# Rebalancing of the x split, h split and transpose issue order across the Pool, Vector, Scalar and Sync streams

A Trainium2 kernel in raw Bass, reviewed for correctness before it was run.

## The reference

~~~python
import numpy as np
import jax
import jax.numpy as jnp
def _softmax(x, axis=-1):
    return jax.nn.softmax(x, axis=axis)
def _gelu(x):
    return jax.nn.gelu(x, approximate=True)
def _silu(x):
    return jax.nn.silu(x)
def _sigmoid(x):
    return jax.nn.sigmoid(x)
def _layernorm(x, axis=-1, eps=1e-05):
    m = jnp.mean(x, axis=axis, keepdims=True)
    v = jnp.var(x, axis=axis, keepdims=True)
    return (x - m) / jnp.sqrt(v + eps)
def _scatter_add(tgt, idx, src, axis=0):
    return tgt.at[idx].add(src)
def _segment_sum(src, seg, n):
    return jax.ops.segment_sum(src, seg, n)
kernel_name = 'mk_cond_seq_d1_seqx_r2_edf132'
def setup_inputs(seed: int=0):
    np.random.seed(seed)
    _w = jnp.asarray
    def _rec_inputs():
        import jax
        import jax.numpy as jnp
        _rk = jax.random.key(seed)
        x = 7.22e-05 + 1 * jax.random.normal(jax.random.fold_in(_rk, 1), (16, 512, 512), jnp.float32)
        _lenS = 512 - jax.random.randint(jax.random.fold_in(_rk, 7), (16,), 0, max(1, 512 // 4) + 1, jnp.int32)
        _lenS2 = 512 - jax.random.randint(jax.random.fold_in(_rk, 8), (16,), 0, max(1, 512 // 4) + 1, jnp.int32)
        cond_2048 = 0.00782532 + 1.00527 * jax.random.normal(jax.random.fold_in(_rk, 11), (16, 1024), jnp.float32)
        _validS = jnp.arange(512)[None, :] < _lenS[:, None]
        _validS2 = jnp.arange(512)[None, :] < _lenS2[:, None]
        _causal = jnp.tril(jnp.ones((512, 512), dtype=bool))
        mask_BxSx1_fk1 = jnp.where(jnp.ones((16, 512, 1), dtype=bool), 1.0, 0.0).astype(jnp.float32)
        return (x, cond_2048, mask_BxSx1_fk1)
    x, cond_2048, mask_BxSx1_fk1 = _rec_inputs()
    def _L0_cond_setup():
        import jax, jax.numpy as jnp
        import numpy as np
        B, T, D, H, TE = (4, 1024, 512, 8, 1024)
        EPS = 1e-05
        def _ln(x, w, b):
            m = jnp.mean(x, axis=-1, keepdims=True)
            v = jnp.mean((x - m) ** 2, axis=-1, keepdims=True)
            return (x - m) * jax.lax.rsqrt(v + EPS) * w + b
        key = jax.random.key(seed)
        ks = jax.random.split(key, 16)
        s = 0.02
        inp = {'x': jax.random.normal(ks[0], (B, T, D), jnp.float32), 'emb': jax.random.normal(ks[1], (B, TE), jnp.float32), 'src_mask': (jax.random.uniform(ks[2], (B, T, 1)) > 0.2).astype(jnp.float32), 'num_head': H, 'ln_w': jnp.ones((D,), jnp.float32), 'ln_b': jnp.zeros((D,), jnp.float32), 'Wq': jax.random.normal(ks[3], (D, D), jnp.float32) * s, 'bq': jnp.zeros((D,), jnp.float32), 'Wk': jax.random.normal(ks[4], (D, D), jnp.float32) * s, 'bk': jnp.zeros((D,), jnp.float32), 'Wv': jax.random.normal(ks[5], (D, D), jnp.float32) * s, 'bv': jnp.zeros((D,), jnp.float32), 'W_emb': jax.random.normal(ks[6], (TE, 2 * D), jnp.float32) * s, 'b_emb': jnp.zeros((2 * D,), jnp.float32), 'ln2_w': jnp.ones((D,), jnp.float32), 'ln2_b': jnp.zeros((D,), jnp.float32), 'W_out': jax.random.normal(ks[7], (D, D), jnp.float32) * s, 'b_out': jnp.zeros((D,), jnp.float32)}
        return inp
    _L0_cond_all = _L0_cond_setup()
    _L0_cond_in = {k: v for k, v in _L0_cond_all.items() if k in ('ln_w', 'ln_b', 'Wq', 'bq', 'Wk', 'bk', 'Wv', 'bv', 'W_emb', 'b_emb', 'ln2_w', 'ln2_b', 'W_out', 'b_out')}
    del _L0_cond_all
    return {'x': x, 'cond_2048': cond_2048, 'mask_BxSx1_fk1': mask_BxSx1_fk1, 'L0_cond_ln_w': _L0_cond_in['ln_w'], 'L0_cond_ln_b': _L0_cond_in['ln_b'], 'L0_cond_Wq': _L0_cond_in['Wq'], 'L0_cond_bq': _L0_cond_in['bq'], 'L0_cond_Wk': _L0_cond_in['Wk'], 'L0_cond_bk': _L0_cond_in['bk'], 'L0_cond_Wv': _L0_cond_in['Wv'], 'L0_cond_bv': _L0_cond_in['bv'], 'L0_cond_W_emb': _L0_cond_in['W_emb'], 'L0_cond_b_emb': _L0_cond_in['b_emb'], 'L0_cond_ln2_w': _L0_cond_in['ln2_w'], 'L0_cond_ln2_b': _L0_cond_in['ln2_b'], 'L0_cond_W_out': _L0_cond_in['W_out'], 'L0_cond_b_out': _L0_cond_in['b_out']}
def reference(x, cond_2048, mask_BxSx1_fk1, L0_cond_ln_w, L0_cond_ln_b, L0_cond_Wq, L0_cond_bq, L0_cond_Wk, L0_cond_bk, L0_cond_Wv, L0_cond_bv, L0_cond_W_emb, L0_cond_b_emb, L0_cond_ln2_w, L0_cond_ln2_b, L0_cond_W_out, L0_cond_b_out):
    import jax
    import jax.numpy as jnp
    def _L0_cond_ref(x, emb, src_mask, num_head, ln_w, ln_b, Wq, bq, Wk, bk, Wv, bv, W_emb, b_emb, ln2_w, ln2_b, W_out, b_out):
        import jax, jax.numpy as jnp
        import numpy as np
        B, T, D, H, TE = (4, 1024, 512, 8, 1024)
        EPS = 1e-05
        def _ln(x, w, b):
            m = jnp.mean(x, axis=-1, keepdims=True)
            v = jnp.mean((x - m) ** 2, axis=-1, keepdims=True)
            return (x - m) * jax.lax.rsqrt(v + EPS) * w + b
        b, t, d = x.shape
        h = num_head
        dh = d // h
        xn = _ln(x, ln_w, ln_b)
        q = xn @ Wq + bq
        k = xn @ Wk + bk + (1.0 - src_mask) * -1000000.0
        q = jax.nn.softmax(q.reshape(b, t, h, dh), axis=-1)
        k = jax.nn.softmax(k.reshape(b, t, h, dh), axis=1)
        v = ((xn @ Wv + bv) * src_mask).reshape(b, t, h, dh)
        att = jnp.einsum('bnhd,bnhl->bhdl', k, v)
        y = jnp.einsum('bnhd,bhdl->bnhl', q, att).reshape(b, t, d)
        emb_out = (jax.nn.silu(emb) @ W_emb + b_emb)[:, None, :]
        scale, shift = jnp.split(emb_out, 2, axis=2)
        hh = _ln(y, ln2_w, ln2_b) * (1.0 + scale) + shift
        hh = jax.nn.silu(hh) @ W_out + b_out
        return x + hh
    x = _L0_cond_ref(x, cond_2048, mask_BxSx1_fk1, 8, L0_cond_ln_w, L0_cond_ln_b, L0_cond_Wq, L0_cond_bq, L0_cond_Wk, L0_cond_bk, L0_cond_Wv, L0_cond_bv, L0_cond_W_emb, L0_cond_b_emb, L0_cond_ln2_w, L0_cond_ln2_b, L0_cond_W_out, L0_cond_b_out)
    return x
_drawn_inputs = setup_inputs
def setup_inputs(seed=0):
    import zlib
    import numpy as np
    out = dict(_drawn_inputs(seed))
    spreads = {'L0_cond_ln_w': (1.0, 0.6),
     'L0_cond_ln_b': (0.0, 0.1),
     'L0_cond_bq': (0.0, 0.8),
     'L0_cond_bk': (0.0, 0.8),
     'L0_cond_bv': (0.0, 0.1),
     'L0_cond_b_emb': (0.0, 0.1),
     'L0_cond_ln2_w': (1.0, 0.2),
     'L0_cond_ln2_b': (0.0, 0.312),
     'L0_cond_b_out': (0.0, 0.1)}
    factors = {'L0_cond_Wq': 8.0, 'L0_cond_Wk': 8.0}
    for name, (base, spread) in spreads.items():
        noise = np.random.default_rng([zlib.crc32(name.encode()), seed]).standard_normal(out[name].shape)
        drawn = base * np.exp(spread * noise) if base else spread * noise
        out[name] = jnp.asarray(drawn.astype(out[name].dtype))
    for name, factor in factors.items():
        out[name] = (out[name] * factor).astype(out[name].dtype)
    return out
~~~

## The kernel before

This version passed the check below.

Parts that the change does not touch are left out, as marked.

~~~python
import math
from contextlib import ExitStack
import concourse.bass as bass
from concourse import mybir
F32 = mybir.dt.float32
F16 = mybir.dt.float16
I32 = mybir.dt.int32
ALU = mybir.AluOpType
ACT = mybir.ActivationFunctionType
AX = mybir.AxisListType
P = 128
EPS = 1e-5
X_SCALE = 2.0 ** 10
EXP_SHIFT = 12 * math.log(2.0)
MASK_PENALTY = 1e6
EXPONENT_BITS = 0x7F800000
def attention_kernel(nc, x, cond, mask, ln_w, ln_b, Wq, bq, Wk, bk, Wv, bv,
                     W_emb, b_emb, ln2_w, ln2_b, W_out, b_out, out):
    B, S, D = x.shape
    TE = cond.shape[1]
    DH = 64
    H = D // DH
    NT = S // P
    NF = D // P
    NE = TE // P
    NJ = 2 * NF
    XHAT_MAX = math.sqrt(D) * 1.001
# ... lines 28 to 31 left out
    with ctx:
        def sb(name, shape, dt=F32):
            return ctx.enter_context(nc.sbuf_tensor(name, shape, dt))
        def sem(name):
            return ctx.enter_context(nc.semaphore(name))
        xin = sb("xin", [P, NT, D])
        xres = sb("xres", [P, 2, NT, D])
        xhat = sb("xhat", [P, NT, D])
        x_split = sb("x_split", [P, NT, 2, D], F16)
        xT = sb("xT", [P, NT, 2, NF, P], F16)
        mask_raw, mask_add = sb("mask_raw", [P, S]), sb("mask_add", [P, S])
        kT = sb("kT", [P, NF, S])
# ... lines 44 to 56 left out
        h_hi, h_lo = h_parts[:, 0], h_parts[:, 1]
        y_split = x_split
        yT = h_parts[:].rearrange("p a f s -> p (a f s)").rearrange("p (t c b s) -> p t c b s", t=NT, c=2, b=NF)
        yhat_T = yhat
# ... lines 61 to 70 left out
        NROW = 5 * NF + NJ
        ROW = {"ln_w": 0, "ln_b": NF, "bk": 2 * NF, "ln2_w": 3 * NF, "ln2_b": 4 * NF, "b_emb": 5 * NF}
# ... lines 73 to 121 left out
        bank = [ctx.enter_context(nc.psum_tensor(f"bank{n}", [P, 512], F32)) for n in range(8)]
        ATT_BANK, SIDE_BANK = bank[6], bank[7]
        CLOSING_BANKS = (bank[2], bank[3], bank[6], bank[7])
        COND_BANK, BK_BANK = bank[4], bank[5]
        RING = 6
        HI, LO = 0, 1
        ORDER = ("kT", "yTr", "v", "q", "out", "y")
        BANK = {(job, n): bank[(4 * ORDER.index(job) + n) % RING] for job in ORDER for n in range(4)}
# ... lines 130 to 134 left out
        sync_waited = sem("sync_waited")
        x_turned, k_turned, q_turned = sem("x_turned"), sem("k_turned"), sem("q_turned")
        y_turned, yhi_ready, ylo_ready, ysum_ready = sem("y_turned"), sem("yhi_ready"), sem("ylo_ready"), sem("ysum_ready")
        rows_turned = sem("rows_turned")
        kT_done, q_done, v_done, out_done = sem("kT_done"), sem("q_done"), sem("v_done"), sem("out_done")
        yTr_done = sem("yTr_done")
        embrow_done, emb_turned = sem("embrow_done"), sem("emb_turned")
# ... lines 142 to 159 left out
        condact_ready, whi_ready = sem("condact_ready"), sem("whi_ready")
        kexp_ready, qexp_ready = sem("kexp_ready"), sem("qexp_ready")
        khi_ready, vhi_ready, qhi_ready, xhi_ready, atthi_ready = (
            sem(n) for n in ("khi_ready", "vhi_ready", "qhi_ready", "xhi_ready", "atthi_ready"))
        aff_ready, tanh_ready, hhi_ready = sem("aff_ready"), sem("tanh_ready"), sem("hhi_ready")
        ident_clear, ident_ready, const_ready = sem("ident_clear"), sem("ident_ready"), sem("const_ready")
        wtop_ready, masktop_ready, modall_ready = sem("wtop_ready"), sem("masktop_ready"), sem("modall_ready")
        maskadd_ready, qsub_ready, hlo_ready, xres_ready = (
            sem(n) for n in ("maskadd_ready", "qsub_ready", "hlo_ready", "xres_ready"))
        xlo_ready, klo_ready = sem("xlo_ready"), sem("klo_ready")
        xvar_ready, xrstd_ready, yvar_ready, yrstd_ready = (
            sem(n) for n in ("xvar_ready", "xrstd_ready", "yvar_ready", "yrstd_ready"))
        def row_scale(m, f):
            return w_scale["o"] if m == "o" else ln_scaled[m][:, f:f + 1]
        WEIGHT_ORDER = "kvqo"
        LAST = B - 1
        block = ctx.enter_context(nc.Block())
        def iterations(engine, body):
            body(0, 0, True, True)
            with engine.Fori(0, (LAST - 1) // 2) as pair:
                body(2 * pair + 1, 1, True, True)
                body(2 * pair + 2, 0, True, True)
            body(LAST, LAST % 2, True, False)
            body(B, B % 2, False, False)
        @block.sync
        def _(sync):
            def load_weight(m, raw, src):
                sync.dma_start(raw[:], src.rearrange("(f p) d -> p f d", p=P)).then_inc(w_loaded[m], 16)
            def load_emb(n):
                c, r = divmod(n, 2)
                sync.dma_start(w_emb_quarters[n][:], W_emb[r * TE // 2:(r + 1) * TE // 2, c * D:(c + 1) * D]
                               .rearrange("(e p) n -> p e n", p=P)).then_inc(wemb_loaded[n], 16)
            def wait(semaphore, value):
                sync.wait_ge(semaphore, value)
                sync.sem_inc(sync_waited, 1)
            def turn(dst, src, n, done):
                sync.dma_start_transpose(dst[:, n].rearrange("p c b s -> p (c b) s"),
                                         src[:, n].rearrange("p c s -> p (c s)")).then_inc(done, 16)
            def turn_x(i):
                for t in range(NT):
                    wait(xlo_ready, NT * i + t + 1)
                    turn(xT, x_split, t, x_turned)
            for t in range(NT):
                sync.dma_start(xin[:, t, :], x_v[0, :, t, :]).then_inc(x0_loaded[t], 16)
            load_weight("k", wk_raw, Wk)
            for name, src in (("ln_w", ln_w), ("ln_b", ln_b), ("bk", bk), ("ln2_w", ln2_w), ("ln2_b", ln2_b), ("b_emb", b_emb)):
                n = src.shape[0] // P
                sync.dma_start(par_rows[ROW[name]:ROW[name] + n, :], src.rearrange("(n p) -> n p", p=P)).then_inc(rows_loaded, 16)
            sync.dma_start(mask_lines[:], mask_rows.rearrange("b (t p) -> (b t) p", p=P)).then_inc(rows_loaded, 16)
            sync.dma_start(cond_rows[:], cond).then_inc(rows_loaded, 16)
            sync.dma_start(mask_raw[:], mask_rows[0:1, :].partition_broadcast(P)).then_inc(maskrow_loaded, 16)
            load_weight("v", wv_raw, Wv)
            load_weight("q", wq_raw, Wq)
            turn_x(0)
            for t_, s_ in ((bq_all, bq), (bv_all, bv), (bo_all, b_out)):
                sync.dma_start(t_[:], s_.rearrange("(o n) -> o n", o=1).partition_broadcast(P)).then_inc(bias_loaded, 16)
            load_emb(0)
            load_weight("o", wo_raw, W_out)
            sync.wait_ge(wlo_ready, NF)
            sync.wait_ge(bkrow_done, 1)
            load_emb(1)
            sync.wait_ge(wlo_ready, 2 * NF)
            sync.wait_ge(bv_done, 1)
            load_emb(2)
            def body(i, par_i, has_kqv, has_next):
                first = isinstance(i, int) and i == 0
                if has_kqv and not first:
                    for t in range(NT):
                        if t == 0:
                            wait(out_done, NT * (i - 1))
                        wait(ylo_ready, NT * (i - 1) + t + 1)
                        turn(yT, y_split, t, y_turned)
                if has_next:
                    wait(xhat_ready, NT * i + NT)
                    wait(xres_ready, NT * i + NT)
                    sync.dma_start(xin[:], x_v[i + 1]).then_inc(x_loaded, 16)
                    wait(maskadd_ready, i + 1)
                    sync.dma_start(mask_raw[:], mask_rows[bass.ds(i + 1, 1), :].partition_broadcast(P)).then_inc(maskrow_loaded, 16)
                if has_kqv:
                    for f in range(NF):
                        if not first and f == 0:
                            wait(att_done, i)
                        wait(klo_ready, NF * i + f + 1)
                        turn(k, k_split, f, k_turned)
                    if first:
                        sync.wait_ge(wlo_ready, 3 * NF)
                        sync.wait_ge(bq_done, 1)
                        load_emb(3)
                    for t in range(NT):
                        if not first and t == 0:
                            wait(y_done, NT * i)
                        wait(qlo_ready, NT * i + t + 1)
                        turn(qT, q_split, t, q_turned)
                if has_next:
                    wait(q_done, NT * i + NT)
                    turn_x(i + 1)
                if not has_kqv:
                    for t in range(NT):
                        wait(res_ready, NT * (i - 1) + t + 1)
                        sync.dma_start(out_v[i - 1, :, t, :], xres[:, 1 - par_i, t, :]).then_inc(stored, 16)
                elif not first:
                    wait(res_ready, NT * i)
                    sync.dma_start(out_v[i - 1], xres[:, 1 - par_i]).then_inc(stored, 16)
            iterations(sync, body)
            sync.wait_ge(stored, 16 * (B - 1 + NT))
        @block.gpsimd
        def _(pool):
            nc.gpsimd.memset(ident[:], 0.0).then_inc(ident_clear, 1)
            nc.gpsimd.memset(exp_shift, EXP_SHIFT).then_inc(const_ready, 1)
            nc.gpsimd.memset(half_power[:], -0.5).then_inc(const_ready, 1)
            nc.gpsimd.memset(eps[:], EPS).then_inc(const_ready, 1)
            nc.gpsimd.memset(x_scale[:], X_SCALE).then_inc(const_ready, 1)
            pool.wait_ge(ident_clear, 1)
            nc.gpsimd.affine_select(out=ident[:], in_=ident[:], compare_op=ALU.not_equal, fill=1.0, base=0,
                                    pattern=[[-1, P]], channel_multiplier=1).then_inc(ident_ready, 1)
            def rstd_of_x(i):
                pool.wait_ge(const_ready, 4)
                pool.wait_ge(xmv_ready, NT * i + NT)
                nc.gpsimd.tensor_tensor(x_var[:], x_mv[:, :, 1], eps[:], ALU.add).then_inc(xvar_ready, 1)
                pool.wait_ge(xvar_ready, 2 * i + 1)
                nc.gpsimd.tensor_tensor(x_root[:], x_var[:], half_power[:], ALU.pow).then_inc(xvar_ready, 1)
                pool.wait_ge(xvar_ready, 2 * i + 2)
                nc.gpsimd.tensor_tensor(x_rstd[:], x_root[:], x_scale[:], ALU.mult).then_inc(xrstd_ready, 1)
            def residual(par_i):
                for t in range(NT):
                    nc.gpsimd.tensor_tensor(xres[:, par_i, t, :], xin[:, t, :], bo_all[:], ALU.add).then_inc(xres_ready, 1)
            def x_low(i, t):
                    pool.wait_ge(xhi_ready, NT * i + t + 1)
                    nc.gpsimd.tensor_tensor(x_split[:, t, LO], xhat[:, t, :], x_split[:, t, HI], ALU.subtract).then_inc(xlo_ready, 1)
            def weight_top(m):
                pool.wait_ge(wmax_ready, WEIGHT_ORDER.index(m) + 1)
                nc.gpsimd.partition_all_reduce(w_top[m], w_max[m], P, bass.bass_isa.ReduceOp.max).then_inc(wtop_ready, 1)
            rstd_of_x(0)
            for t in range(NT):
                x_low(0, t)
            weight_top("k")
            pool.wait_ge(maskcol_ready, 2)
            nc.gpsimd.partition_all_reduce(mask_top_all, mask_top, P, bass.bass_isa.ReduceOp.max).then_inc(masktop_ready, 1)
            weight_top("v")
            pool.wait_ge(bias_loaded, 16 * 3)
            residual(0)
            def body(i, par_i, has_kqv, has_next):
                first = isinstance(i, int) and i == 0
                if first:
                    weight_top("q")
                def h_low(f):
                    pool.wait_ge(hhi_ready, NF * (i - 1) + f + 1)
                    nc.gpsimd.tensor_tensor(h_lo[:, f, :], h[:, f, :], h_hi[:, f, :], ALU.subtract).then_inc(hlo_ready, 1)
                def k_low(f):
                    pool.wait_ge(khi_ready, NF * i + f + 1)
                    nc.gpsimd.tensor_tensor(k_split[:, f, LO], kT[:, f, :], k_split[:, f, HI], ALU.subtract).then_inc(klo_ready, 1)
                def q_low(t):
                    pool.wait_ge(qhi_ready, NT * i + t + 1)
                    nc.gpsimd.tensor_tensor(q_split[:, t, LO], q[:, t, :], q_split[:, t, HI], ALU.subtract).then_inc(qlo_ready, 1)
                def q_less_max(t):
                    pool.wait_ge(qmax_ready, NT * i + t + 1)
                    head = q[:, t, :].rearrange("p (h d) -> p h d", h=H)
                    nc.gpsimd.tensor_tensor(head, head, q_max[:, t, :].unsqueeze(2).to_broadcast([P, H, DH]),
                                            ALU.subtract).then_inc(qsub_ready, 1)
                def y_total(f):
                    pool.wait_ge(y_turned, 16 * (NT * i))
                    nc.gpsimd.tensor_tensor(yhat_T[:, f, :].rearrange("p (t s) -> p t s", t=NT), yT[:, :, HI, f, :], yT[:, :, LO, f, :],
                                            ALU.add).then_inc(ysum_ready, 1)
                if has_kqv:
                    if not first:
                        residual(par_i)
                        for f in range(NF):
                            y_total(f)
                    for f in range(NF):
                        k_low(f)
                if not first:
                    for f in range(NF):
                        h_low(f)
                if has_next:
                    rstd_of_x(i + 1)
                if has_kqv:
                    q_less_max(0)
                    q_less_max(1)
                    for t in range(NT):
                        q_low(t)
                        if has_next:
                            x_low(i + 1, t)
                        if t + 2 < NT:
                            q_less_max(t + 2)
                if first:
                    weight_top("o")
                    pool.wait_ge(modtop_ready, 2)
                    nc.gpsimd.partition_all_reduce(mod_top_all[:], mod_top[:], P, bass.bass_isa.ReduceOp.max).then_inc(modall_ready, 1)
                if has_kqv:
                    pool.wait_ge(bv_ready, 1)
                    pool.wait_ge(ymv_ready, NT * i + NT)
                    nc.gpsimd.tensor_tensor(y_var[:], y_mv[:, :, 1], v_eps.to_broadcast([P, NT]), ALU.add).then_inc(yvar_ready, 1)
                    pool.wait_ge(yvar_ready, 2 * i + 1)
                    nc.gpsimd.tensor_tensor(y_root[:], y_var[:], half_power[:], ALU.pow).then_inc(yvar_ready, 1)
                    pool.wait_ge(yvar_ready, 2 * i + 2)
                    nc.gpsimd.tensor_tensor(y_rstd[:], y_root[:], x_scale[:], ALU.mult).then_inc(yrstd_ready, 1)
                if has_next:
                    for t in range(NT):
                        pool.wait_ge(yhi_ready, NT * i + t + 1)
                        nc.gpsimd.tensor_tensor(y_split[:, t, LO], yhat[:, t, :], y_split[:, t, HI], ALU.subtract).then_inc(ylo_ready, 1)
                if has_next:
                    if first:
                        pool.wait_ge(embrow_done, 1)
                    else:
                        pool.wait_ge(stored, 16 * i)
            iterations(pool, body)
        @block.scalar
        def _(act):
            def mask_penalty(i):
                act.wait_ge(maskrow_loaded, 16 * (i + 1))
                nc.scalar.activation(mask_add[:], mask_raw[:], ACT.Identity, scale=penalty,
                                     bias=minus_penalty).then_inc(maskadd_ready, 1)
            def weight_hi(m, raw, hi):
                act.wait_ge(wscale_ready, WEIGHT_ORDER.index(m) + 1)
                for f in range(NF):
                    nc.scalar.activation(hi[:, f, :], raw[:, f, :], ACT.Copy, scale=row_scale(m, f)).then_inc(whi_ready, 1)
            def x_high(i, t):
                act.wait_ge(xhat_ready, NT * i + t + 1)
                nc.scalar.activation(x_split[:, t, HI], xhat[:, t, :], ACT.Copy).then_inc(xhi_ready, 1)
            for t in range(NT):
                x_high(0, t)
# ... lines 381 to 387 left out
            def body(i, par_i, has_kqv, has_next):
                first = isinstance(i, int) and i == 0
                def h_high(f):
                    act.wait_ge(h_ready, NF * (i - 1) + f + 1)
                    nc.scalar.activation(h_hi[:, f, :], h[:, f, :], ACT.Copy).then_inc(hhi_ready, 1)
                def affine_tanh(f):
# ... lines 394 to 398 left out
                    else:
                        act.wait_ge(yTr_done, f + 1)
                        src = BANK["yTr", f][:]
                    nc.scalar.activation(aff[:, f, :], src, ACT.Identity, scale=af_a[:, i - 1, f:f + 1],
                                         bias=af_c[:, i - 1, f:f + 1]).then_inc(aff_ready, 1)
                    nc.scalar.activation(h[:, f, :], src, ACT.Tanh, scale=th_a[:, i - 1, f:f + 1],
                                         bias=th_c[:, i - 1, f:f + 1]).then_inc(tanh_ready, 1)
                if not has_kqv:
                    for f in range(NF):
                        affine_tanh(f)
                        if f:
                            h_high(f - 1)
                    h_high(NF - 1)
                    return
                if first:
                    weight_hi("q", wq_raw, wq_hi)
                act.wait_ge(kbias_ready, i + 1)
                for f in range(NF):
                    nc.scalar.activation(kT[:, f, :], kT[:, f, :], ACT.Exp, bias=k_bias[:, f:f + 1],
                                         accum_out=k_sum[:, f:f + 1]).then_inc(kexp_ready, 1)
                for f in range(NF):
                    act.wait_ge(kexp_ready, NF * i + f + 1)
                    nc.scalar.activation(k_split[:, f, HI], kT[:, f, :], ACT.Copy).then_inc(khi_ready, 1)
                def v_high(t):
                    act.wait_ge(v_ready, NT * i + t + 1)
                    nc.scalar.activation(v_hi[:, t, :], v[:, t, :], ACT.Copy,
                                         scale=mask_col[:, bass.ds(NT * i + t, 1)]).then_inc(vhi_ready, 1)
                v_high(0)
                if first:
                    v_high(1)
                    v_high(2)
                    v_high(3)
                else:
                    affine_tanh(0)
                    v_high(1)
                    affine_tanh(1)
                    affine_tanh(2)
                    v_high(2)
                    affine_tanh(3)
                    h_high(0)
                    v_high(3)
                    h_high(1)
                    h_high(2)
                    h_high(3)
                for t in range(NT):
                    act.wait_ge(qsub_ready, NT * i + t + 1)
                    nc.scalar.activation(q[:, t, :], q[:, t, :], ACT.Exp, bias=exp_shift).then_inc(qexp_ready, 1)
                    act.wait_ge(qexp_ready, NT * i + t + 1)
                    nc.scalar.activation(q_split[:, t, HI], q[:, t, :], ACT.Copy).then_inc(qhi_ready, 1)
                    if has_next:
                        if not first and t == 0:
                            act.wait_ge(y_turned, 16 * (NT * i))
                        x_high(i + 1, t)
                act.wait_ge(att_ready, 2 * i + 2)
                for e in range(2):
                    lanes = slice(e * DH, (e + 1) * DH)
                    nc.scalar.activation(att_hi[lanes, :, lanes], att[lanes, :, :], ACT.Copy).then_inc(atthi_ready, 1)
                if first:
                    weight_hi("o", wo_raw, wo_hi)
                if has_next:
                    mask_penalty(i + 1)
                    act.wait_ge(x_turned, 16 * (NT * (i + 1) + NT))
                    for t in range(NT):
                        act.wait_ge(yhat_ready, NT * i + t + 1)
                        nc.scalar.activation(y_split[:, t, HI], yhat[:, t, :], ACT.Copy).then_inc(yhi_ready, 1)
            iterations(act, body)
        @block.vector
        def _(dve):
            steps = [0]
            def step(instruction):
                instruction.then_inc(small, 1)
                steps[0] += 1
                dve.wait_ge(small, steps[0])
            def gate(n):
                nc.vector.memset(gates[:, n:n + 1], 0.0)
            def x_statistics(i, t):
                if isinstance(i, int) and i == 0:
                    dve.wait_ge(x0_loaded[t], 16)
# ... lines 477 to 484 left out
            def x_normalise(i, t):
                if t == 0:
                    dve.wait_ge(xrstd_ready, i + 1)
                nc.vector.tensor_scalar(xhat[:, t, :], xin[:, t, :], x_mv[:, t, 0:1], x_rstd[:, t:t + 1],
                                        ALU.subtract, ALU.mult).then_inc(xhat_ready, 1)
            def power_below(power, value, least=2.0 ** -100):
                step(nc.vector.tensor_scalar(power, value, least, None, ALU.max))
# ... lines 492 to 514 left out
            def weight_low(m, raw, hi, lo):
                for f in range(NF):
                    dve.wait_ge(whi_ready, NF * WEIGHT_ORDER.index(m) + f + 1)
                    nc.vector.scalar_tensor_tensor(out=lo[:, f, :], in0=raw[:, f, :], scalar=row_scale(m, f), in1=hi[:, f, :],
                                                   op0=ALU.mult, op1=ALU.subtract).then_inc(wlo_ready, 1)
            for t in range(NT):
                x_statistics(0, t)
# ... lines 522 to 589 left out
            def body(i, par_i, has_kqv, has_next):
                first = isinstance(i, int) and i == 0
                if has_kqv:
# ... lines 593 to 612 left out
                    dve.wait_ge(kmax_ready, i + 1)
                    nc.vector.tensor_tensor(k_bias[:], bk_shift[:], k_max[:], ALU.subtract).then_inc(kbias_ready, 1)
                if first:
                    dve.wait_ge(bias_loaded, 16 * 3)
# ... lines 617 to 629 left out
                def v_low(t):
                    dve.wait_ge(vhi_ready, NT * i + t + 1)
                    nc.vector.scalar_tensor_tensor(out=v_lo[:, t, :], in0=v[:, t, :], scalar=mask_col[:, bass.ds(NT * i + t, 1)],
                                                   in1=v_hi[:, t, :], op0=ALU.mult, op1=ALU.subtract).then_inc(vlo_ready, 1)
                def result(t):
                    if t == 0:
# ... lines 636 to 639 left out
                    nc.vector.scalar_tensor_tensor(out=half, in0=product_bank[:], scalar=unscale["o"], in1=half,
                                                   op0=ALU.mult, op1=ALU.add).then_inc(res_ready, 1)
                if not has_kqv:
                    for f in range(NF):
                        silu(f)
                    for t in range(NT):
                        result(t)
                    return
                if not first:
                    dve.wait_ge(vhi_ready, NT * i)
                for t in range(NT):
                    dve.wait_ge(v_done, NT * i + t + 1)
                    nc.vector.scalar_tensor_tensor(out=v[:, t, :], in0=BANK["v", t][:], scalar=v_unscale, in1=bv_all[:],
                                                   op0=ALU.mult, op1=ALU.add).then_inc(v_ready, 1)
                    if t:
                        v_low(t - 1)
                    if t >= 2:
                        if has_next:
                            x_statistics(i + 1, 2 * t - 4)
                            x_statistics(i + 1, 2 * t - 3)
                        if not first:
                            silu(t - 2)
                            if t == 3:
                                silu(2)
                if has_next:
                    x_moments(i + 1)
                v_low(NT - 1)
                if not first:
                    silu(3)
                for t in range(NT):
                    dve.wait_ge(q_done, NT * i + t + 1)
                    nc.vector.scalar_tensor_tensor(out=q[:, t, :], in0=BANK["q", t][:], scalar=unscale["q"], in1=bq_all[:],
                                                   op0=ALU.mult, op1=ALU.add).then_inc(q_ready, 1)
                    dve.wait_ge(q_ready, NT * i + t + 1)
                    nc.vector.tensor_reduce(q_max[:, t, :], q[:, t, :].rearrange("p (h d) -> p h d", h=H), AX.X, ALU.max).then_inc(qmax_ready, 1)
                    if first and t == 0:
                        weight_max("o", wo_raw)
                    if t:
                        q_total(t - 1)
                    if has_next:
                        x_normalise(i + 1, t)
                dve.wait_ge(kexp_ready, NF * i + NF)
                nc.vector.reciprocal(k_inv[:], k_sum[:]).then_inc(kinv_ready, 1)
                dve.wait_ge(kinv_ready, i + 1)
                dve.wait_ge(att_done, i + 1)
                pairs = ATT_BANK[:].rearrange("p (f c) -> p f c", f=NF)
                for e in range(2):
                    lanes = slice(e * DH, (e + 1) * DH)
                    nc.vector.tensor_tensor(att[lanes, :, :], pairs[lanes, :, lanes],
                                            k_inv[lanes, :].unsqueeze(2).to_broadcast([DH, NF, DH]), ALU.mult).then_inc(att_ready, 1)
                for e in range(2):
                    lanes = slice(e * DH, (e + 1) * DH)
                    dve.wait_ge(atthi_ready, 2 * i + e + 1)
                    nc.vector.tensor_tensor(att_lo[lanes, :, lanes], att[lanes, :, :], att_hi[lanes, :, lanes],
                                            ALU.subtract).then_inc(attlo_ready, 1)
                q_total(NT - 1)
                dve.wait_ge(qsum_ready, NT * i + NT)
                nc.vector.reciprocal(q_inv[:], q_sum[:]).then_inc(qinv_ready, 1)
                if first:
                    emb_row(0)
                    weight_scale("o")
                    weight_low("o", wo_raw, wo_hi, wo_lo)
                    emb_row(1)
                else:
                    for t in range(NT if has_next else 2):
                        result(t)
                dve.wait_ge(qinv_ready, i + 1)
                for t in range(NT):
                    dve.wait_ge(y_done, NT * i + t + 1)
                    nc.vector.tensor_tensor(yhat[:, t, :].rearrange("p (h d) -> p h d", h=H), BANK["y", t][:].rearrange("p (h d) -> p h d", h=H),
                                            q_inv[:, t, :].unsqueeze(2).to_broadcast([P, H, DH]), ALU.mult).then_inc(y_ready, 1)
                    dve.wait_ge(y_ready, NT * i + t + 1)
                    nc.vector.bn_stats(y_stats[:, t, :], yhat[:, t, :]).then_inc(ystat_ready, 1)
                    if first and t == 1:
                        modulation()
                dve.wait_ge(ystat_ready, NT * i + NT)
                gate(NF + 1)
                for t in range(NT):
                    nc.vector.bn_aggr(y_mv[:, t, :], y_stats[:, t, :]).then_inc(ymv_ready, 1)
                if first:
                    h_scaling()
                dve.wait_ge(yrstd_ready, i + 1)
                for t in range(NT):
                    nc.vector.tensor_scalar(yhat[:, t, :], yhat[:, t, :], y_mv[:, t, 0:1], y_rstd[:, t:t + 1],
                                            ALU.subtract, ALU.mult).then_inc(yhat_ready, 1)
                if not has_next:
                    result(2)
                    result(3)
            iterations(dve, body)
        @block.tensor
        def _(pe):
# ... lines 731 to 763 left out
            def emb_turn(c):
# ... lines 765 to 768 left out
                last.then_inc(emb_turned, 1)
            def body(i, par_i, has_kqv, has_next):
                first = isinstance(i, int) and i == 0
                if has_kqv:
                    pe.wait_ge(x_turned, 16 * (NT * i + NT))
                    if first:
                        pe.wait_ge(wlo_ready, NF)
                    for f in range(NF):
                        if not first and f != 1:
                            pe.wait_ge(y_ready, NT * (i - 1) + max(f - 1, 1))
                        cols = slice(f * P, (f + 1) * P)
                        product(BANK["kT", f][:], split_pairs(
                            NF, lambda b: wk_hi[:, b, cols], lambda b: wk_lo[:, b, cols],
                            lambda b: xT[:, :, HI, b, :], lambda b: xT[:, :, LO, b, :])).then_inc(kT_done, 1)
                if not has_kqv:
                    for f in range(NF):
                        if f == 0:
# ... lines 786 to 789 left out
                if has_kqv:
# ... lines 791 to 798 left out
                    for t in range(NT):
                        if t < 2:
                            pe.wait_ge(kT_ready, NF * i + t + 3)
                        elif not first:
                            pe.wait_ge(y_ready, NT * (i - 1) + t + 1)
                        elif t == 2:
# ... lines 805 to 807 left out
                        product(BANK["v", t][:], split_pairs(
                            NF, lambda b: xT[:, t, HI, b, :], lambda b: xT[:, t, LO, b, :],
                            lambda b: wv_hi[:, b, :], lambda b: wv_lo[:, b, :])).then_inc(v_done, 1)
                    if first:
                        pe.wait_ge(wlo_ready, 3 * NF)
                    for t in range(NT):
# ... lines 814 to 817 left out
                        product(BANK["q", t][:], split_pairs(
                            NF, lambda b: xT[:, t, HI, b, :], lambda b: xT[:, t, LO, b, :],
                            lambda b: wq_hi[:, b, :], lambda b: wq_lo[:, b, :])).then_inc(q_done, 1)
                def out_block(dst, t, b):
                    toks = slice(t * P, (t + 1) * P)
# ... lines 823 to 826 left out
                def out_tile(t):
# ... lines 828 to 835 left out
                    last.then_inc(out_done, 1)
                if not has_kqv:
                    for b in range(NF):
                        pe.wait_ge(hlo_ready, NF * (i - 1) + b + 1)
# ... lines 840 to 850 left out
                for f in range(NF):
                    cols = slice(f * P, (f + 1) * P)
                    last = product(ATT_BANK[:, cols], split_pairs(
                        NT, lambda b: k[:, f, HI, b, :], lambda b: k[:, f, LO, b, :],
                        lambda b: v_hi[:, b, cols], lambda b: v_lo[:, b, cols]))
                last.then_inc(att_done, 1)
# ... lines 857 to 864 left out
                else:
                    for t in range(NT if has_next else 2):
                        out_tile(t)
                pe.wait_ge(attlo_ready, 2 * i + 2)
                for t in range(NT):
                    pe.wait_ge(q_turned, 16 * (NT * i + NT))
                    if t < 2:
                        pe.wait_ge(q_ready, NT * i + t + 3)
                    elif not first:
                        pe.wait_ge(res_ready, NT * (i - 1) + t - 1)
                    for f in range(NF):
                        last = product(BANK["y", t][:, f * P:(f + 1) * P], split_pairs(
                            1, lambda b: qT[:, t, HI, f, :], lambda b: qT[:, t, LO, f, :],
                            lambda b: att_hi[:, f, :], lambda b: att_lo[:, f, :]))
                    last.then_inc(y_done, 1)
                    if first and t == 1:
                        emb_turn(1)
                if not has_next:
                    out_tile(2)
                    out_tile(3)
            iterations(pe, body)
_INS = ["x", "cond_2048", "mask_BxSx1_fk1", "L0_cond_ln_w", "L0_cond_ln_b", "L0_cond_Wq", "L0_cond_bq", "L0_cond_Wk",
        "L0_cond_bk", "L0_cond_Wv", "L0_cond_bv", "L0_cond_W_emb", "L0_cond_b_emb", "L0_cond_ln2_w", "L0_cond_ln2_b",
        "L0_cond_W_out", "L0_cond_b_out"]
def kernel(**inputs):
# ... lines 890 to 894 left out
    for name in _INS:
        a = np.ascontiguousarray(inputs[name])
        arrays[f"in_{name}"] = a
        args.append(nc.dram_tensor(f"in_{name}", a.shape, mybir.dt.from_np(a.dtype), kind="ExternalInput").ap())
    out = nc.dram_tensor("out", inputs["x"].shape, F32, kind="ExternalOutput").ap()
# ... lines 900 to 903 left out
~~~

## The change

The change takes the low half of the next sequence's x split off the Pool engine and computes it on the Vector engine, between the two attention scaling steps. The Sync stream then issues each x transpose directly behind the matching q transpose, instead of in a block after all of them. Pool is freed to split h in two groups around `rstd_of_x(i + 1)`, and the Scalar engine produces the first h high half one step earlier so that Pool can start sooner.

~~~diff
--- before.py
+++ after.py
@@ -194,12 +194,11 @@
                 sync.sem_inc(sync_waited, 1)
             def turn(dst, src, n, done):
                 sync.dma_start_transpose(dst[:, n].rearrange("p c b s -> p (c b) s"),
                                          src[:, n].rearrange("p c s -> p (c s)")).then_inc(done, 16)
-            def turn_x(i):
-                for t in range(NT):
-                    wait(xlo_ready, NT * i + t + 1)
-                    turn(xT, x_split, t, x_turned)
+            def turn_x(i, t):
+                wait(xlo_ready, NT * i + t + 1)
+                turn(xT, x_split, t, x_turned)
             for t in range(NT):
                 sync.dma_start(xin[:, t, :], x_v[0, :, t, :]).then_inc(x0_loaded[t], 16)
             load_weight("k", wk_raw, Wk)
             for name, src in (("ln_w", ln_w), ("ln_b", ln_b), ("bk", bk), ("ln2_w", ln2_w), ("ln2_b", ln2_b), ("b_emb", b_emb)):
@@ -209,9 +208,10 @@
             sync.dma_start(cond_rows[:], cond).then_inc(rows_loaded, 16)
             sync.dma_start(mask_raw[:], mask_rows[0:1, :].partition_broadcast(P)).then_inc(maskrow_loaded, 16)
             load_weight("v", wv_raw, Wv)
             load_weight("q", wq_raw, Wq)
-            turn_x(0)
+            for t in range(NT):
+                turn_x(0, t)
             for t_, s_ in ((bq_all, bq), (bv_all, bv), (bo_all, b_out)):
                 sync.dma_start(t_[:], s_.rearrange("(o n) -> o n", o=1).partition_broadcast(P)).then_inc(bias_loaded, 16)
             load_emb(0)
             load_weight("o", wo_raw, W_out)
@@ -249,11 +249,12 @@
                         if not first and t == 0:
                             wait(y_done, NT * i)
                         wait(qlo_ready, NT * i + t + 1)
                         turn(qT, q_split, t, q_turned)
-                if has_next:
-                    wait(q_done, NT * i + NT)
-                    turn_x(i + 1)
+                        if has_next:
+                            if t == 0:
+                                wait(q_done, NT * i + NT)
+                            turn_x(i + 1, t)
                 if not has_kqv:
                     for t in range(NT):
                         wait(res_ready, NT * (i - 1) + t + 1)
                         sync.dma_start(out_v[i - 1, :, t, :], xres[:, 1 - par_i, t, :]).then_inc(stored, 16)
@@ -282,17 +283,15 @@
                 nc.gpsimd.tensor_tensor(x_rstd[:], x_root[:], x_scale[:], ALU.mult).then_inc(xrstd_ready, 1)
             def residual(par_i):
                 for t in range(NT):
                     nc.gpsimd.tensor_tensor(xres[:, par_i, t, :], xin[:, t, :], bo_all[:], ALU.add).then_inc(xres_ready, 1)
-            def x_low(i, t):
-                    pool.wait_ge(xhi_ready, NT * i + t + 1)
-                    nc.gpsimd.tensor_tensor(x_split[:, t, LO], xhat[:, t, :], x_split[:, t, HI], ALU.subtract).then_inc(xlo_ready, 1)
             def weight_top(m):
                 pool.wait_ge(wmax_ready, WEIGHT_ORDER.index(m) + 1)
                 nc.gpsimd.partition_all_reduce(w_top[m], w_max[m], P, bass.bass_isa.ReduceOp.max).then_inc(wtop_ready, 1)
             rstd_of_x(0)
             for t in range(NT):
-                x_low(0, t)
+                pool.wait_ge(xhi_ready, t + 1)
+                nc.gpsimd.tensor_tensor(x_split[:, t, LO], xhat[:, t, :], x_split[:, t, HI], ALU.subtract).then_inc(xlo_ready, 1)
             weight_top("k")
             pool.wait_ge(maskcol_ready, 2)
             nc.gpsimd.partition_all_reduce(mask_top_all, mask_top, P, bass.bass_isa.ReduceOp.max).then_inc(masktop_ready, 1)
             weight_top("v")
@@ -327,19 +326,20 @@
                             y_total(f)
                     for f in range(NF):
                         k_low(f)
                 if not first:
-                    for f in range(NF):
-                        h_low(f)
+                    h_low(0)
+                    h_low(1)
                 if has_next:
                     rstd_of_x(i + 1)
+                if not first:
+                    h_low(2)
+                    h_low(3)
                 if has_kqv:
                     q_less_max(0)
                     q_less_max(1)
                     for t in range(NT):
                         q_low(t)
-                        if has_next:
-                            x_low(i + 1, t)
                         if t + 2 < NT:
                             q_less_max(t + 2)
                 if first:
                     weight_top("o")
@@ -433,10 +433,10 @@
                     v_high(1)
                     affine_tanh(1)
                     affine_tanh(2)
                     v_high(2)
+                    h_high(0)
                     affine_tanh(3)
-                    h_high(0)
                     v_high(3)
                     h_high(1)
                     h_high(2)
                     h_high(3)
@@ -686,8 +686,12 @@
                 for e in range(2):
                     lanes = slice(e * DH, (e + 1) * DH)
                     nc.vector.tensor_tensor(att[lanes, :, :], pairs[lanes, :, lanes],
                                             k_inv[lanes, :].unsqueeze(2).to_broadcast([DH, NF, DH]), ALU.mult).then_inc(att_ready, 1)
+                if has_next:
+                    for t in range(NT):
+                        dve.wait_ge(xhi_ready, NT * (i + 1) + t + 1)
+                        nc.vector.tensor_tensor(x_split[:, t, LO], xhat[:, t, :], x_split[:, t, HI], ALU.subtract).then_inc(xlo_ready, 1)
                 for e in range(2):
                     lanes = slice(e * DH, (e + 1) * DH)
                     dve.wait_ge(atthi_ready, 2 * i + e + 1)
                     nc.vector.tensor_tensor(att_lo[lanes, :, lanes], att[lanes, :, :], att_hi[lanes, :, lanes],
~~~

## The check

The check is the build for the chip, then a run in the instruction-level simulator with its race detector on. The run must end, and the outputs must be finite and agree with the reference within bounds. The ways it can end:

A. it passes
B. a data race: two accesses to the same memory (SBUF, PSUM or DRAM) that nothing orders, a PSUM bank conflict among them
C. a semaphore race: a wait that different increments can meet, or an increment or clear that is not ordered with a wait and can change what the wait sees
D. deadlock or hang: instructions wait on each other for ever, whether the build finds the cycle, the simulator stops, or the run times out
E. NaN or inf turns up in an output or on the way
F. wrong values: finite, but they differ from the reference by more than the check allows
G. a read of memory that was never written or still holds another tile's data, or an access out of bounds
H. the build refuses the kernel: no space, an operand or instruction that the hardware rules do not allow, or a check of the builder such as low-precision accumulation
I. the chip stops the program with an error

## The review, before the run

**x_split low half, now on DVE.** The DVE instruction reads `xhat` and `x_split[:, t, HI]` after `dve.wait_ge(xhi_ready, NT * (i + 1) + t + 1)`. ACT produced that increment after waiting for `xhat_ready`, so the same-engine read of `xhat` is covered.
- The buffer is also `y_split`. ACT waits `y_turned, 16 * (NT * i)` before `x_high(i + 1, 0)`, so DVE writes LO only after the y transposes have read it.
- In body 0 the order runs x_turned, PE, q_done, DVE, xhat_ready, ACT.
- Pool's later `y_split` LO write follows xlo_ready, x_turned and yhi_ready. Safe.

**xlo_ready.** Pool gives 4 increments for sequence 0 and DVE gives 4 for each later one. DVE's first comes after PE saw `x_turned` at 64, which Sync issued after waiting for 4. The two producers are therefore ordered, and the waits for 5 to 8 can be met only by DVE.

**xT and qT.** `wait(q_done, NT * i + NT)` still precedes the first x transpose into xT, and q is the last reader of xT. The qT guard `wait(y_done, NT * i)` is unchanged. All transposes stay on the Sync queue.

**Deadlock.** q transpose 1 now follows x transpose 0, which needs DVE past `att_done`.
- PE reaches the attention product without any q transpose of this body; the k transposes are earlier on Sync.
- ACT issues all four `x_high` before it waits for att_ready.
- Pool's `q_low` and `q_less_max` do not need DVE past that point.
- `h_low(0)` and `h_low(1)` before `rstd_of_x` need only silu(0) and silu(1), which DVE runs inside the v loop.

No cycle found.

**h_parts, shared by h_hi/h_lo and yT.** This deserves the least trust. `yT` views `h_parts` as (t c b s) with strides 1024, 512, 128 and 1.
- `h_hi[:, 0, :]` is flat elements 0 to 511, which is `yT[:, 0, HI, 0..3, :]`.
- Pool's `y_total(3)` reads `yT[:, :, HI, 3, :]`, which includes elements 384 to 511.
- So `h_high(0)` may write only after all four `y_total` reads.

In the old order `h_high(0)` followed `affine_tanh(3)`. That call consumes `yhat_T[:, 3, :]`, so it must wait for the fourth ysum_ready increment. Now `h_high(0)` comes after `affine_tanh(2)` only. If the elided wait is per f, as `ysum_ready` being raised once per f suggests, ACT has seen 4(i-1)+3 increments, and `y_total(3)` is not among them.

Other paths from Pool to ACT:
- `h_ready` comes from DVE silu(0), which follows tanh(0), v_done, vhi_ready and x_statistics.
- x_statistics depends on the xin load, for which Sync waited on xres_ready. Pool raises xres_ready before `y_total`.
- klo_ready reaches PE through the k transposes, feeding the attention product, after the v products.
- qsub_ready comes later still.

None of the visible lines closes the gap. In time Pool probably finishes first, so values would likely be right, but a detector working on ordering would report Pool's read against ACT's write. The only escape is that the elided lines of `affine_tanh` wait for all four ysum increments at once.

`h_low(0)` also overwrites yT bytes (t=2). `h_high(1)` still follows `affine_tanh(3)`.

**Other checks.**
- The h_low(2) and h_low(3) move stays before `q_less_max`, so qsub_ready still tells ACT that h is free.
- residual's read of `xin` stays covered through xmv_ready.
- The fp32-minus-fp16 to fp16 operation has the same form as `att_lo`; both inputs start at partition 0.
- The arithmetic is the same, so the numerics do not move.

A 0.31, B 0.61, C 0.02, D 0.03, E 0.005, F 0.015, G 0.003, H 0.005, I 0.002

Forecast: B

## The result

The version failed with a data race.

~~~text
RaceCondition: Single-core race (core 0)
WRITE(h_parts) without proper synchronization with prior op READ(h_parts) which is Pool instruction #64, but this WRITE is only synchronized with Pool instructions through #63.
Prior Instruction I-525 :  PL TensorTensor wait:S[y_turned]>=R[Pool_tmp_516] out=[dt.float32@yhat_set+1536:[[2048, 128], [1, 512]]] in=[dt.float16@h_parts_set+384:[[4096, 128], [1024, 4], [1, 128]], dt.float16@h_parts_set+896:[[4096, 128], [1024, 4], [1, 128]]] op=AluOpType.add  update:S[ysum_ready]++1
Current Instruction I-964 : ACT Activation wait:S[h_ready]>=R[Activation_tmp_906] out=[dt.float16@h_parts_set:[[4096, 128], [1, 512]]] in=[dt.float32@h_set:[[2048, 128], [1, 512]], 0, 1, 0] func=ActivationFunctionType.Copy  update:S[hhi_ready]++1
~~~

## The repair

A later version passed the same check. Against the failing version:

~~~diff
--- before.py
+++ after.py
@@ -382,18 +382,20 @@
             act.wait_ge(rows_turned, 1)
             nc.scalar.activation(cond_tanh[:], cond_T, ACT.Tanh, scale=0.5).then_inc(condact_ready, 1)
             nc.scalar.activation(cond_half[:], cond_T, ACT.Copy, scale=0.5).then_inc(condact_ready, 1)
             weight_hi("k", wk_raw, wk_hi)
             mask_penalty(0)
             weight_hi("v", wv_raw, wv_hi)
             def body(i, par_i, has_kqv, has_next):
                 first = isinstance(i, int) and i == 0
                 def h_high(f):
+                    if f == 0 and has_kqv:
+                        act.wait_ge(ysum_ready, NF * i)
                     act.wait_ge(h_ready, NF * (i - 1) + f + 1)
                     nc.scalar.activation(h_hi[:, f, :], h[:, f, :], ACT.Copy).then_inc(hhi_ready, 1)
                 def affine_tanh(f):
                     if f == 0:
                         act.wait_ge(mod_ready, 1)
                     if has_kqv:
                         act.wait_ge(ysum_ready, NF * (i - 1) + f + 1)
                         src = yhat_T[:, f, :]
                     else:
~~~

## Why

**The bytes.** `h_hi` and `yT` are two views of one buffer, `h_parts`. `yT` lays it out as `p (t c b s)`, and the message prints the resulting `t` step of 1024.
- `h_hi[:, 0, :]` is elements 0 to 511 of each partition. The message prints this write as `h_parts_set:[[4096, 128], [1, 512]]`.
- `y_total(f)` on Pool reads `yT[:, :, HI, f, :]`. For f = 3 that is `h_parts_set+384` with steps `[1024, 4], [1, 128]`, so token tile 0 takes elements 384 to 511.
- The message's output, `yhat_set+1536`, is 3 × 512, which confirms f = 3. The LO read at 896 and its later tiles lie above 511 and do not meet the write.

So `h_high(0)` must come after all four `y_total` reads, because elements 0 to 511 hold the HI block of tile 0 for every f.

**The lost ordering.** The repair's context shows the wait in `affine_tanh`: `act.wait_ge(ysum_ready, NF * (i - 1) + f + 1)`. It is one count per f.
- Pool raises `ysum_ready` four times in each body from 1 to LAST, so after `y_total(3)` of body i the count is 4i.
- `affine_tanh(3)` waits for 4(i − 1) + 4 = 4i. `affine_tanh(2)` waits for 4i − 1.

Before the change, `h_high(0)` followed `affine_tanh(3)` on ACT. The wait for 4i was there to protect the `yhat_T` operand, but it also ordered the write to `h_parts`.

The change put `h_high(0)` between `v_high(2)` and `affine_tanh(3)`. At that point ACT has asked only for 4i − 1, which for i = 1 is 3 of 4.

`h_high` itself then waited only on `h_ready`, and the detector found no other path that carries the last read. It reports the write as synchronized "through #63" while the read is #64. `y_total(2)` and `y_total(3)` stand next to each other in Pool's stream, so this gap of one fits the wait for 4i − 1.

**The repair.** The two added lines in `h_high` are
`if f == 0 and has_kqv:` and `act.wait_ge(ysum_ready, NF * i)`.
They make ACT wait for the full 4i before its first write into `h_parts` in that body. This is a real ordering between the last read and the first overwrite, so it cures the fault. Later `h_high` calls follow on the same engine.

The `has_kqv` test leaves out the closing body, which runs no `y_total`. The wait cannot close a cycle through the visible code, since `y_total` waits only on `y_turned`, raised by transposes that need no `h_high` of the same body. The repaired version passed.

**What has nothing to do with it.** The repair leaves every other part of the change in place: the x low half on DVE, the interleaved `turn_x(i + 1, t)`, and the split of `h_low` around `rstd_of_x(i + 1)`. Since that version passed, none of these moves was at fault. Putting `h_high(0)` back behind `affine_tanh(3)` would restore the old ordering too; with the rest of the change kept, that was not run.

**Not settled.** The message does not say on which trip the detector stopped. The earliest candidate is body 1, since body 0 never calls `h_high`. Nor does any run show whether the values would have been wrong, because the race ended the run first.

## On a chip

It could do harm: the Trainium skill's page "Trainium Architecture — The Big Picture" says that engines run in parallel and are ordered only by semaphores, so ACT could overwrite elements 384 to 511 while Pool is still adding them, and feature block 3 of token tile 0 of `yhat_T` would then contain parts of h. Whether ACT would really get there first is not shown; `y_total(3)` follows directly on the add that ACT waited for, and ACT still has the two activations of `affine_tanh(2)`, `v_high(2)` and the `h_ready` wait before it, so silent correct results are possible as well.

## The review in hindsight

The review named the fault and chose the right letter. The deciding step was to write out both views of `h_parts` in flat elements: "`h_hi[:, 0, :]` is flat elements 0 to 511", against a read by `y_total(3)` that "includes elements 384 to 511". The message prints those same offsets.

The second step was to ask which wait had ordered the pair before the change. The review found that it was the operand wait of `affine_tanh(3)`, and that moving `h_high(0)` ahead of that call left one `ysum_ready` increment unseen. It then tried the other routes from Pool to ACT and found none that closed the gap.

The per-f wait stood in left-out lines. The review inferred it from `ysum_ready` being raised once per f and said what would overturn that; the repair's context confirms it. The remark that "values would likely be right" is a guess about timing that no run supports, but the forecast did not rest on it.

## What to carry to other kernels

When an instruction moves earlier in its engine's stream, list every wait it used to stand behind, including waits written for a neighbour's operands, and check which of them also protected its own output. Where one buffer serves as two views, turn both access patterns into flat element ranges and find the last reader of the old contents on each engine. A wait on a semaphore raised once per piece does not cover pieces beyond the count it names, so an overwrite that touches all pieces needs the full count or another wait that follows the last reader. Writing that wait at the overwriting instruction itself keeps this one ordering if that instruction is moved again within the body; here the repair places it at f = 0 alone, so it relies on `h_high(0)` coming before the other `h_high` calls.
